# Gated recurrence, normalisation and top-4 mixture of experts with shared expert

A Trainium2 kernel in raw Bass, and a series of changes to it. Each change is traced through the code, then its result is given.

The kernel walks 4096 tokens in eight steps of `TT` = 512: the TensorEngine forms the decay and input products in `psA`, ScalarE applies the activations, and the normalised rows `y` are turned through `psC` to compute gate logits. VectorE takes the four largest logits per token, and ranks computed on the TensorEngine help assign each chosen row a place in a DRAM buffer. Shared and routed feed-forward blocks of 256 or 384 rows follow, with values and weights held as float16 high and low parts, products summed in `psA` and `psB`, and transposing DMAs from SP filling the `xb` slots. Every engine runs its own instruction stream, and named counting semaphores order all traffic between engines and DMAs. Some counters are seeded by GpSimd so that the first turns find their slots free.

## The inputs

The reference program's inputs, by name, type and shape:

~~~text
L0_attn_x: float32 [2, 2048, 256]
L0_attn_Wd: float32 [256, 256]
L0_attn_bd: float32 [256]
L0_attn_Wi: float32 [256, 256]
L0_attn_bi: float32 [256]
L0_attn_gamma: float32 [256]
L0_attn_beta: float32 [256]
L0_ffn_Wg: float32 [8, 256]
L0_ffn_routing_bias: float32 [8]
L0_ffn_W1: float32 [8, 682, 256]
L0_ffn_W2: float32 [8, 682, 256]
L0_ffn_W3: float32 [8, 256, 682]
L0_ffn_Ws1: float32 [682, 256]
L0_ffn_Ws2: float32 [682, 256]
L0_ffn_Ws3: float32 [256, 682]
~~~

## The kernel

This version passes the check below. Parts that the changes do not touch are left out, as marked.

~~~python
from contextlib import ExitStack
import numpy as np
import concourse.bass as bass
from concourse import mybir
P = 128
ALU = mybir.AluOpType
ACT = mybir.ActivationFunctionType
F32 = mybir.dt.float32
F16 = mybir.dt.float16
U32 = mybir.dt.uint32
AX_X = mybir.AxisListType.X
I32 = mybir.dt.int32
LN_EPS = 1e-5
TT = 512
JT = TT // P
TB = 256
JB = TB // P
TL = 384
JL = TL // P
XS = 16.0
WS = 64.0
def dims(H, D):
    full = H // P
    rem = H - full * P
    return full, rem, D // P
class Tally:
    def __init__(self, eng, sem, per_turn=0, turn=0):
        self.eng, self.sem, self.base, self.n = eng, sem, turn * per_turn, 0
    def add(self, ins):
        self.n += 1
        return ins.then_inc(self.sem, 1)
    def wait(self):
        self.eng.wait_ge(self.sem, self.base + self.n)
def build(nc, xT, x_tok, small, wpack, out):
    E1 = wpack.shape[0]
    E = E1 - 1
    K = 4
    N, D = x_tok.shape
    B = 2
    H = 682
    FC, REM, KD = dims(H, D)
    NC = FC + 1
    NT = N // P
    NSTEP = N // TT
    AHEAD = 2
    EARLY = NSTEP - AHEAD
    NS = N // TB
    S1 = 9
    SA = S1 * JB // JL
    assert SA * JL == S1 * JB
    S2 = NS - S1
    NR = (K * N // P + 2 * E) // JB
    MW = KD * (2 * FC + 1) * P
    DW = NC * D
    HVS = 4
    SLOTS = 3
    GS = 3
    FLIGHT = 3
    FIELD_BITS = 7
    FIELD = 1 << FIELD_BITS
    R2 = 64
    Q = 32
    QV = REM - Q
    MIXED = [(0, Q + 2 * QV), (R2, R2 + Q)]
    BIG = 32768.0
    GW = E + K
    CHOSEN = 3.0e38
    PAST = -3.0e38
    EARLY_TILES = NT - JT
    EARLY_CHOSEN = 8
    OG, OB, OR, OC, OGW = 0, D, 2 * D, 2 * D + E, 2 * D + E + 4
    OW = OGW + KD * E
    SM = OW + 2 * KD * D
    NG = K * N // P + 2 * E
    LOADS = 16 * (JL + 1)
    TAIL_BANK = 3
    assert small.shape[1] == SM and KD == 2 and B == 2 and JB == 2 and NG * P < BIG
    assert HVS == 4 and NC == 6
    assert NT < FIELD and NR < FIELD and (NG + 1) * FIELD ** 2 < 1 << 24
    OWN = [[], [0, 1], [2], [3], [4], [5], [6]]
    EXTRA = [0, 2, 2, 3, 2, 0, 0]
    assert OWN[-1]
    assert len(EXTRA) == S2 and sum(EXTRA) == S1 and sorted(sum(OWN, [])) == list(range(S2))
    RW = D + E
    xs = nc.dram_tensor("rows_by_place", [NG * P, RW], F32, kind="Internal").ap()
    xs_values = xs[:, 0:D].bitcast(F16)
    ctx = ExitStack()
    with ctx:
        def sb(name, shape, dt):
            return ctx.enter_context(nc.sbuf_tensor(name, shape, dt))
        def sem(name):
            return ctx.enter_context(nc.semaphore(name))
        sm = sb("sm", [P, SM], F32)
        ident = sb("ident", [P, P], F32)
        tri = sb("tri", [P, P], F16)
        ones = sb("ones", [P, P], F16)
        zeros = sb("zeros", [P, RW], F32)
        y_sum = sb("y_sum", [P, NT, RW], F32)
        y = y_sum[:, :, 0:D]
        y_rows = sb("y_rows", [P, NT, RW], F32)
        y_values = y_rows[:, :, 0:D].bitcast(F16)
        y_hl = y_values.rearrange("p n (s d) -> p n s d", s=2)
        y_weights = y_rows[:, :, D:RW]
        work = sb("work", [P, 13, KD * TT], F32)
        def kt(n):
            return work[:, n, :].rearrange("p (k t) -> p k t", k=KD)
        def jd(n):
            return work[:, n, :].rearrange("p (j d) -> p j d", j=JT)
        xt, dec, inj, st, u, zr = ([v(2 * n + b) for b in range(B)]
                                   for n, v in enumerate((kt, kt, kt, kt, jd, jd)))
        yT = kt(12)
        SETW = (MW + DW) // (KD * TT) + 1
        assert 2 * SETW <= 10
# ... lines 114 to 116 left out
        start_state = sb("start_state", [P, 1], F32)
        half_beta = sb("half_beta", [P, D], F32)
        stat1 = [sb(f"stat1{b}", [P, JT, 3], F32) for b in range(B)]
        stat2 = [sb(f"stat2{b}", [P, JT, 3], F32) for b in range(B)]
        ve = sb("ve", [P, JT], F32)
        rs1 = [sb(f"rs1{b}", [P, JT], F32) for b in range(B)]
        rs2 = [sb(f"rs2{b}", [P, JT], F32) for b in range(B)]
        nm2 = sb("nm2", [P, JT], F32)
        nb2 = [sb(f"nb2{b}", [P, JT], F32) for b in range(B)]
        gate_room = sb("gate_room", [P, NT, GW], F32)
        gate = gate_room[:, :, 0:E]
        chosen = sb("chosen", [P, NT, GW], F32)
        top = sb("top", [P, NT, 8], F32)
        best = sb("best", [P, NT, 8], F32)
        ex = sb("ex", [P, NT, E], F32)
        es = sb("es", [P, NT], F32)
        iota_r = sb("iota_r", [P, JB], F32)
        mask_h = sb("mask_h", [P, NT, E], F16)
        seg = sb("seg", [P, E, NT], F32)
# ... lines 136 to 149 left out
        def weight_set(flat):
            return (flat[:, 0:2 * MW].rearrange("p (s n) -> p s n", s=2),
                    flat[:, 2 * MW:2 * (MW + DW)].rearrange("p (s n) -> p s n", s=2))
# ... lines 153 to 155 left out
        SH = 2
# ... lines 157 to 169 left out
        psA = ctx.enter_context(nc.psum_tensor("psA", [P, 4, 512], F32))
        psB = ctx.enter_context(nc.psum_tensor("psB", [P, 2, 512], F32))
        psC = ctx.enter_context(nc.psum_tensor("psC", [P, 2, 512], F32))
# ... lines 173 to 198 left out
        moments2_ready = sem("moments2_ready")
        rstd1_ready = sem("rstd1_ready")
        rstd2_ready = sem("rstd2_ready")
        first_normed = sem("first_normed")
        y_ready = sem("y_ready")
        y_high_ready = sem("y_high_ready")
        y_low_ready = sem("y_low_ready")
        yT_ready = sem("yT_ready")
        yT_turned = sem("yT_turned")
        logits_summed = sem("logits_summed")
        logits_ready = sem("logits_ready")
        shifted_ready = sem("shifted_ready")
        exps_ready = sem("exps_ready")
        early_steps = sem("early_steps")
        route_steps = sem("route_steps")
        mask_ready = sem("mask_ready")
        ranks_ready = sem("ranks_ready")
        blocks_ready = sem("blocks_ready")
        places_ready = sem("places_ready")
        pad_places_ready = sem("pad_places_ready")
        payload_ready = sem("payload_ready")
        scattered = [[sem(f"scattered{k}_{i}") for i in range(FLIGHT if k == 0 else 2)] for k in range(K)]
        pads_written = [sem(f"pads_written{e}") for e in range(E)]
        weight_set_ready = sem("weight_set_ready")
        first_high_ready = sem("first_high_ready")
        first_low_ready = sem("first_low_ready")
        rows_marked = sem("rows_marked")
        sets_free = sem("sets_free")
        xb_loaded = sem("xb_loaded")
        spare_filled = sem("spare_filled")
        up_ready = sem("up_ready")
        silu_ready = sem("silu_ready")
        gated_ready = sem("gated_ready")
        gated_high_ready = sem("gated_high_ready")
        high_doubled = sem("high_doubled")
        gated_low_ready = sem("gated_low_ready")
        down_ready = sem("down_ready")
        down_read = sem("down_read")
        rows_stored = sem("rows_stored")
# ... lines 238 to 246 left out
        def two_groups(rows):
            return rows.rearrange("p j d -> p d j")
        def pair_stats(stats, q):
            return stats[:, JB * q:JB * (q + 1), :].rearrange("p j c -> p (j c)")
        def chunk_bank(c, T):
            return c % HVS if T <= TB else 2 * (c % 2)
        def second_product(c, T):
            bank = chunk_bank(c, T)
            return psA[:, bank, TB:TB + T] if T <= TB else psA[:, bank + 1, 0:T]
        def down_sum(j):
            return psB[:, j, 0:D] if j < JB else psA[:, TAIL_BANK, 0:D]
        def gated_rows(g, c, r, end, T):
            if isinstance(g, int) and g < 2 or c % SLOTS == 0:
                return g32[r:end, c % SLOTS, 0:T]
            return psC[r:end, c % SLOTS - 1, 0:T]
# ... lines 262 to 268 left out
        HALF = 2 * KD * P
        wdi = sm[:, OW:SM].rearrange("p (m w k e) -> p m w k e", m=KD, w=2, k=KD)
        NCONST = 13
        WARM = 10
        BRIDGE = 6
        steps = range(NSTEP)
        MP = MW // 4
        pieces = [(a * MP, MP) for a in range(4)] + [(MW, DW // 2), (MW + DW // 2, DW // 2)]
        UP_PIECES = 4
        def parts_of(w, a, m):
            return [(wa[w][:, i, a:a + m] if a < MW else w3[w][:, i, a - MW:a - MW + m]) for i in range(2)]
        def whole(a, m):
            return m if a + m < MW + DW else m - D
        LOW_ORDER = [*range(0, NSTEP, B), *range(1, NSTEP, B)]
        def low_rank(s):
            return LOW_ORDER.index(s) + 1
        def step_of(n):
            return B * (n % (NT // B) // JT) + n // (NT // B)
        def tok(s):
            return (s % B) * (N // B) + s // B * TT
        def counted(eng, sem_, value):
            eng.wait_ge(sem_, value)
            eng.sem_inc(passed, 1)
        def one_row(ap, t):
            return ap[:, bass.ds(t, 1), :].rearrange("p a d -> p (a d)")
        def one(ap, t):
            return ap[:, bass.ds(t, 1), :].rearrange("p a d -> p (a d)")
        moves_rows = (nc.sync, nc.scalar)
        def expert_row(eng, e):
            word = eng.value_load(blocks[0:1, bass.ds(e, 1)], min_val=1, max_val=(NG + 1) * FIELD ** 2 - 1)
            groups = eng.snap(word & (FIELD - 1), min_val=1, max_val=NT)
            first = eng.snap((word >> FIELD_BITS) & (FIELD - 1), min_val=0, max_val=NR)
            group = eng.snap(word >> (2 * FIELD_BITS), min_val=0, max_val=NG) if eng in moves_rows else None
            return eng.snap(groups >> 1), eng.snap(groups & 1), first, group
        def pair_rows(eng, p):
# ... lines 304 to 309 left out
            return [(eng.snap(n[0] >> 1), eng.snap(n[0] & 1), first, None),
                    (eng.snap(n[1] >> 1), eng.snap(n[1] & 1), eng.snap(first + ((n[0] + 1) >> 1)), None)]
        def early_slot(i):
            return 4 + (SA - i) % 2
        def late_slot(i):
            return (i - S1) % 2
# ... lines 316 to 318 left out
            def rows_from(n):
                return None if group is None else group + JB * n
# ... lines 321 to 328 left out
        def blocks_until(eng, e):
            full, odd, first, _ = expert_row(eng, e)
            return eng.snap(eng.snap(first + full) + odd)
        FINISH = [[S1 + q for q in OWN[i]] + list(range(sum(EXTRA[:i]), sum(EXTRA[:i + 1]))) for i in range(S2)]
        LOTS = [i for i in range(S2) if FINISH[i]]
        POOL_LOT = len(LOTS) - 2
        ORDER = []
# ... lines 336 to 346 left out
        def _(sp):
            def load_wdi(m):
                sp.dma_start(sm[:, OW + m * HALF:OW + (m + 1) * HALF], small[:, OW + m * HALF:OW + (m + 1) * HALF])\
                    .then_inc(wdi_loaded[m], 16)
            load_wdi(0)
            spare = K * N
            def fill_spare():
                sp.wait_ge(consts_ready, NCONST)
                sp.dma_start(xs[spare:NG * P, :].rearrange("(n p) d -> p n d", p=P),
                             zeros[:, :].unsqueeze(1).to_broadcast([P, NG - spare // P, RW])).then_inc(spare_filled, 16)
            def room_for(b):
                if not isinstance(b, int):
                    counted(sp, xb_loaded, LOADS * b)
                    counted(sp, up_ready, NC * (b - 1))
                    return
                if b > 0:
                    sp.wait_ge(xb_loaded, LOADS * b)
                if b > 1:
                    sp.wait_ge(up_ready, NC * (b - 1))
            def load_shared(b, n, J, slot):
                room_for(b)
                for j in range(J):
                    sp.dma_start_transpose(out=xb[slot][:, :, j * P:(j + 1) * P],
                                           in_=one_row(y_values, n + j)).then_inc(xb_loaded, 16)
                sp.sem_inc(xb_loaded, LOADS - 16 * J)
            def load_ahead(i):
                sp.wait_ge(y_low_ready, max(low_rank(step_of(n)) for n in range(JL * i, JL * (i + 1))))
                load_shared(i, JL * i, JL, early_slot(i))
            def load_turned(s):
                if s >= B:
                    sp.wait_ge(products_ready, 4 * (s - B) + 4)
                sp.dma_start(xt[s % B], xT[:, :, tok(s):tok(s) + TT]).then_inc(xT_loaded[s % B], 16)
            def load_residual(s):
                sp.dma_start(u[s], x_tok[tok(s):tok(s) + TT, :].rearrange("(j p) d -> p j d", p=P))\
                    .then_inc(first_x_loaded[s], 16)
# ... lines 382 to 394 left out
            for s in steps:
                if B <= s + 1 < NSTEP:
                    fill_residual(s + 1)
                if s + AHEAD + 1 < NSTEP:
                    load_turned(s + AHEAD + 1)
                if s == 1:
                    fill_spare()
                if s == EARLY:
                    load_ahead(0)
            for i in range(1, SA):
                load_ahead(i)
            sp.wait_ge(blocks_ready, 1)
            def load_rows(T, b, group, slot):
                room_for(SA + b)
                J = T // P
                for j in range(J):
                    r0 = nc.s_assert_within(sp.snap((group + j) * P), 0, (NG - 1) * P)
                    sp.dma_start_transpose(out=xb[slot][:, :, j * P:(j + 1) * P], in_=xs_values[bass.ds(r0, P), :])\
                        .then_inc(xb_loaded, 16)
                if J < JL:
                    sp.sem_inc(xb_loaded, LOADS - 16 * (J + 1))
                counted(sp, down_read, SA + b)
                r0 = nc.s_assert_within(sp.snap(group * P), 0, (NG - J) * P)
                sp.dma_start(row_weights[slot][:, :, :],
                             xs[bass.ds(r0, T), D:RW].rearrange("(j p) e -> p j e", p=P)).then_inc(xb_loaded, 16)
            for e in range(E):
                row = expert_row(sp, e)
                if e < K:
                    for i, landed in enumerate(scattered[e]):
                        sp.wait_ge(landed, 16 * len(range(i, NT, len(scattered[e]))))
                sp.wait_ge(pads_written[e], 16 * JB)
                expert_blocks(sp, e % 2, row, load_rows)
            r = blocks_until(sp, E - 1)
            for i in range(S1, NS):
                load_shared(r + SA + (i - S1), JB * i, JB, late_slot(i))
        @block.gpsimd
        def _(pool):
            pool.memset(zeros[:, :], 0.0).then_inc(consts_ready, 1)
            pool.memset(ones[:, :], 1.0).then_inc(consts_ready, 1)
            pool.memset(ident[:, :], 0.0).then_inc(bases_written, 1)
            pool.memset(tri[:, :], 1.0).then_inc(bases_written, 1)
            pool.memset(seg[:, :, :], 1.0).then_inc(bases_written, 1)
            pool.wait_ge(bases_written, 3)
            pool.affine_select(out=ident[:, :], in_=ident[:, :], compare_op=ALU.not_equal, fill=1.0, base=0,
                               pattern=[[-1, P]], channel_multiplier=1).then_inc(consts_ready, 1)
            pool.affine_select(out=tri[:, :], in_=tri[:, :], compare_op=ALU.is_gt, fill=0.0, base=0,
# ... lines 441 to 444 left out
            pool.memset(start_state[:, :], 0.0).then_inc(consts_ready, 1)
            pool.memset(y_sum[:, :, D:RW], 0.0).then_inc(consts_ready, 1)
            pool.memset(g_hi[:, :, :], 0.0).then_inc(consts_ready, 1)
            pool.memset(gate_room[:, :, E:GW], PAST).then_inc(consts_ready, 1)
            pool.memset(best[:, :, K:8], PAST).then_inc(consts_ready, 1)
            pool.iota(iota_r[:, :], pattern=[[P, JB]], base=0, channel_multiplier=1,
                      allow_small_or_imprecise_dtypes=True).then_inc(consts_ready, 1)
            pool.sem_inc(down_read, 1)
            pool.sem_inc(gated_ready, HVS)
            pool.sem_inc(gated_low_ready, SLOTS)
            pool.sem_inc(rows_stored, 16)
            pool.wait_ge(small_loaded, 16)
            pool.wait_ge(consts_ready, NCONST)
            t = Tally(pool, pool_steps)
            def rstd1(s):
                b = s % B
                pool.wait_ge(moments1_ready, s + 1)
                t.add(pool.tensor_scalar(ve[:, :], stat1[b][:, :, 2], 4.0 / D, 4.0 * LN_EPS, ALU.mult, ALU.add))
                t.wait()
                pool.tensor_tensor(rs1[b][:, :], ve[:, :], neg_half[:, 0:JT], ALU.pow).then_inc(rstd1_ready, 1)
            def rstd2(s):
# ... lines 466 to 476 left out
            def add_x(s):
                b = s % B
                pool.wait_ge(u_filled[b], 16 * (s // B))
                pool.dma_start(u[b], x_tok[tok(s):tok(s) + TT, :].rearrange("(j p) d -> p j d", p=P),
                               accum_op=ALU.add).then_inc(x_loaded[b], 16)
            def add_beta(s):
                pool.wait_ge(first_x_loaded[s], 16)
                pool.tensor_tensor(u[s], u[s], half_beta[:, :].unsqueeze(1).to_broadcast([P, JT, D]), ALU.add)\
                    .then_inc(residual_ready, 1)
            def fetch(n):
                pool.dma_start(stage[:, :], wpack[n]).then_inc(weights_loaded, 16)
            def high_part(t, w, a, m):
                t.add(pool.tensor_scalar(parts_of(w, a, m)[0], stage[:, a:a + m], WS, 1.0, ALU.mult, ALU.mult))
                t.add(pool.tensor_scalar(stage[:, a:a + m], stage[:, a:a + m], WS, 1.0, ALU.mult, ALU.mult))
# ... lines 491 to 529 left out
            def conversion(n):
                return Tally(pool, convert_steps, 3 * len(pieces) + 3, n - 2)
            def convert(n, w):
                t = conversion(n)
                for i in range(2 * len(pieces)):
                    convert_step(t, n, w, i)
            pool.wait_ge(products_ready, 4 * NSTEP)
            pool.wait_ge(states_turned, 2 * NSTEP)
            pool.wait_ge(first_normed, NSTEP)
            pool.sem_inc(sets_free, 1)
            pool.wait_ge(rows_marked, 8)
# ... lines 541 to 580 left out
            def second_beside(n):
                if n == 17:
                    pool.wait_ge(first_low_ready, len(pieces) + len(MIXED))
                    fetch(2)
                second(n)
            def first_pads(n):
                if n == NT - JB:
                    pool.wait_ge(pad_places_ready, 1)
                    pad_rows(0)
# ... lines 590 to 612 left out
            def combine(k):
                if k == 0:
                    pool.wait_ge(down_read, SA + 1)
                order = range(NT) if k < K - 1 else [n for q in ORDER for n in range(q * JB, (q + 1) * JB)]
                for n in order:
                    gather(k, n)
# ... lines 619 to 645 left out
        def _(act):
# ... lines 647 to 651 left out
            def acts(s, ms=range(KD)):
                b = s % B
                if s >= B:
                    act.wait_ge(states_ready, 2 * (s - B) + 2)
                for m in ms:
                    act.wait_ge(products_ready, 4 * s + 2 * m + 1)
                    act.activation(dec[b][:, m, :], psA[:, 2 * m, :], ACT.Sigmoid, bias=bd[:, m:m + 1])\
                        .then_inc(products_read, 1)
                    act.wait_ge(products_ready, 4 * s + 2 * m + 2)
                    act.activation(inj[b][:, m, :], psA[:, 2 * m + 1, :], ACT.Identity, bias=bi[:, m:m + 1])\
                        .then_inc(products_read, 1)
            def normed(s):
                b = s % B
                g0 = tok(s) // P
                act.wait_ge(rstd2_ready, s + 1)
                for j in range(JT):
                    last = act.activation(y[:, g0 + j, :], zr[b][:, j, :], ACT.Identity,
                                          scale=rs2[b][:, j:j + 1], bias=nb2[b][:, j:j + 1])
                last.then_inc(y_ready, 1)
                act.wait_ge(y_ready, s + 1)
                act.activation(y_hl[:, g0:g0 + JT, 0, :], y[:, g0:g0 + JT, :], ACT.Copy, scale=XS)\
                    .then_inc(y_high_ready, 1)
            def turned(s):
                act.wait_ge(yT_turned, s + 1)
                act.activation(yT, psC[:, :, :], ACT.Copy).then_inc(yT_ready, 1)
            def shared_high(i):
                a, m = pieces[i]
                if i == 0:
                    act.wait_ge(weights_loaded, 16)
                act.activation(parts_of(SH, a, m)[0], stage[:, a:a + m], ACT.Copy, scale=WS)\
                    .then_inc(shared_high_ready, 1)
            for s in range(AHEAD):
                acts(s)
            for s in steps:
                if s:
                    normed(s - 1)
                if s + AHEAD < NSTEP:
                    acts(s + AHEAD, [0])
                if s:
                    turned(s - 1)
                if s + AHEAD < NSTEP:
                    acts(s + AHEAD, [1])
                if s < len(pieces):
                    shared_high(s)
            def last_rows():
                normed(NSTEP - 1)
                turned(NSTEP - 1)
            def ffn_block(g, T=TB, ahead=None, beside=None):
                def silu(c):
                    act.wait_ge(up_ready, NC * g + c + 1)
                    act.wait_ge(gated_ready, NC * g + c + 1 - SLOTS + HVS)
                    n = P if c < FC else R2
                    r0 = 0 if c < FC else R2
                    act.activation(sil[r0:r0 + n, c % SLOTS, 0:T], psA[0:n, chunk_bank(c, T), 0:T], ACT.Silu,
                                   scale=1.0 / (XS * WS)).then_inc(silu_ready, 1)
                def high(c):
                    act.wait_ge(gated_ready, NC * g + c + 1 + HVS)
                    n = P if c < FC else R2
                    act.activation(g_hi[0:n, c, 0:T], gated_rows(g, c, 0, n, T), ACT.Copy).then_inc(gated_high_ready, 1)
                    if c == FC:
                        act.wait_ge(gated_high_ready, NC * g + c + 1)
                        act.activation(g_hi[R2 + Q:P, c, 0:T], g_hi[0:Q, c, 0:T], ACT.Copy).then_inc(high_doubled, 1)
                first = 2 if ahead else 1
                for c in range(first):
                    silu(c)
                if ahead:
                    ahead()
                for c in range(first, NC):
                    if beside:
                        beside(c - 1)
                    if ahead:
                        high(c - first)
                        silu(c)
                    else:
                        silu(c)
                        high(c - first)
                for c in range(NC - first, NC):
                    high(c)
            def expert_rows(e, T, b, group, slot):
                ffn_block(b + SA, T)
                act.wait_ge(xb_loaded, LOADS * (b + SA) + LOADS)
                act.wait_ge(down_ready, b + SA + 1)
                act.wait_ge(rows_stored, 16 * b + 16)
                J = T // P
                for j in range(J):
                    last = act.activation(eb[:, j, :], down_sum(j), ACT.Copy,
                                          scale=row_weights[slot][:, j, e:e + 1])
                last.then_inc(down_read, 1)
                act.wait_ge(down_read, b + SA + 2)
                r0 = nc.s_assert_within(act.snap(group * P), 0, (NG - J) * P)
                act.dma_start(xs[bass.ds(r0, T), 0:D].rearrange("(j p) d -> p j d", p=P), eb[:, 0:J, :])\
                    .then_inc(rows_stored, 16)
            def first_high(i):
                a, m = pieces[i]
                if i == 0:
                    act.wait_ge(weights_loaded, 32)
                    act.wait_ge(states_ready, 2 * NSTEP)
                act.activation(parts_of(0, a, m)[0], stage[:, a:a + m], ACT.Copy, scale=WS)\
                    .then_inc(first_high_ready, 1)
            ffn_block(0, TL, ahead=last_rows)
            ffn_block(1, TL)
            act.wait_ge(shifted_ready, 1)
            act.activation(ex[:, :, :], ex[:, :, :], ACT.Exp).then_inc(exps_ready, 1)
# ... lines 755 to 773 left out
            BESIDE = 3
# ... lines 775 to 811 left out
        def _(pe):
            def products(s, ms=range(KD)):
# ... lines 814 to 816 left out
                for m in ms:
                    if s == 0:
                        pe.wait_ge(wdi_loaded[m], 16)
                    if s == 0 and m == 0:
# ... lines 821 to 824 left out
                        for w in range(2):
                            for k in range(1, KD):
                                last = pe.matmul(psA[:, w, :], wdi[:, 0, w, k, :], xt[0][:, k, :],
                                                 start=False, stop=(k == KD - 1))
                            last.then_inc(products_ready, 1)
                        continue
                    for w in range(2):
# ... lines 832 to 834 left out
                        for k in range(KD):
                            last = pe.matmul(psA[:, q, :], wdi[:, m, w, k, :], xt[b][:, k, :],
                                             start=(k == 0), stop=(k == KD - 1))
                        last.then_inc(products_ready, 1)
            def states(s):
                b = s % B
                pe.wait_ge(states_ready, 2 * s + 2)
                for h in range(2):
                    if s:
                        pe.wait_ge(states_read, 2 * (s - 1) + h + 1)
                    for j in range(2):
                        for m in range(KD):
                            t0 = (2 * h + j) * P
                            last = pe.transpose(psB[:, h, j * D + m * P:j * D + (m + 1) * P],
                                                st[b][:, m, t0:t0 + P], ident[:, :])
                    last.then_inc(states_turned, 1)
            def y_turned(s):
                g0 = tok(s) // P
                if s:
                    pe.wait_ge(logits_ready, s)
                if s >= EARLY - 1:
                    for _ in range(BRIDGE):
                        pe.matmul(psC[:, 0, :], ones[:, :], zeros[:, 0:D].bitcast(F16), start=True, stop=True)
                pe.wait_ge(y_ready, s + 1)
                for k in range(KD):
                    for j in range(JT):
                        last = pe.transpose(psC[:, k, j * P:(j + 1) * P], y[:, g0 + j, k * P:(k + 1) * P], ident[:, :])
                last.then_inc(yT_turned, 1)
            def gates(s):
                pe.wait_ge(yT_ready, s + 1)
                for j in range(JT):
                    for k in range(KD):
                        last = pe.matmul(psC[:, 0, j * E:(j + 1) * E], yT[:, k, j * P:(j + 1) * P],
                                         wg[:, k * E:(k + 1) * E], start=(k == 0), stop=(k == KD - 1))
                last.then_inc(logits_summed, 1)
            def ranks():
                pe.wait_ge(mask_ready, 1)
                m = mask_h[:, :, :].rearrange("p t e -> p (t e)")
                pe.matmul(psC[:, 1, 0:NT * E], tri[:, :], m, start=True, stop=True)
                pe.matmul(psC[:, 1, NT * E:2 * NT * E], ones[:, :], m, start=True, stop=True).then_inc(ranks_ready, 1)
            def up(w, g, chunks, T=TB, slot=0, beside=None):
                W = wa[w][:, :, :].rearrange("p s (k c n) -> p s k c n", k=KD, n=P)
                def side(dst, ci):
                    for k in range(KD):
                        for n, (ws, xs_) in enumerate([(0, 0), (0, 1), (1, 0)]):
                            last = pe.matmul(dst, W[:, ws, k, ci, :], xb[slot][:, KD * xs_ + k, 0:T],
                                             start=(k == 0 and n == 0), stop=(k == KD - 1 and n == 2))
                    return last
                pe.wait_ge(xb_loaded, LOADS * g + LOADS)
                for c in chunks:
                    if T <= TB:
                        before = c - 4 if c >= 4 else (c + 4 if c + 4 < NC else c) - NC
                    else:
                        before = c - 2 if c >= 2 else (-1 if c == 0 else TAIL_BANK - NC)
                    pe.wait_ge(gated_ready, NC * g + before + 1 + HVS)
                    if c == (TAIL_BANK if T <= TB else TAIL_BANK // 2):
                        pe.wait_ge(down_read, g + 1)
                    last = side(psA[:, chunk_bank(c, T), 0:T], 2 * c)
                    if c < FC:
                        last = side(second_product(c, T), 2 * c + 1)
                    last.then_inc(up_ready, 1)
                    if beside:
                        beside(c)
            def down(w, g, T=TB):
                W3 = w3[w][:, :, :].rearrange("p s (c d) -> p s c d", d=D)
                for c in range(NC):
                    pe.wait_ge(gated_low_ready, NC * g + c + 1 + SLOTS)
                    if c == FC:
                        pe.wait_ge(high_doubled, g + 1)
                    for j in range(T // P):
                        o = down_sum(j)
                        if c < FC:
                            for n, (a, ws) in enumerate([(g_hi, 0), (g_hi, 1), (g_lo, 0)]):
                                pe.matmul(o, a[:, c, j * P:(j + 1) * P], W3[:, ws, c, :],
                                          start=(c == 0 and n == 0), stop=False)
                        else:
                            last = pe.matmul(o, g_hi[:, c, j * P:(j + 1) * P], W3[:, 1, c, :], start=False, stop=True)
                last.then_inc(down_ready, 1)
            def ffn_block(w, g, T=TB, slot=0, between=None, beside=None):
                up(w, g, range(NC), T, slot, beside)
                if between:
                    between()
                down(w, g, T)
            def row_regs(name):
                return nc.alloc_registers(name, engines=[pe.engine])
# ... lines 920 to 925 left out
            def load_pair(p):
                nc.regs_mov(pair_words[p],
                            pe.value_load(pairs[0:1, p:p + 1], min_val=1, max_val=(NT + 1) * FIELD ** 2 - 1))
# ... lines 929 to 951 left out
            def expert_turns(w, beside):
# ... lines 953 to 960 left out
                with pe.If_ne(odd_of[w][pe.engine], 0):
                    past = pe.snap(past_of[w], donate=True, min_val=SA, max_val=SA + NR)
                    ffn_block(w, past, TL, 4 + w, beside=beside)
            pe.wait_ge(consts_ready, 2)
            for _ in range(WARM):
                pe.matmul(psC[:, 0, :], ones[:, :], zeros[:, 0:D].bitcast(F16), start=True, stop=True)
            products(0)
            products(1, [0])
# ... lines 969 to 972 left out
            for s in steps:
                if s == EARLY:
                    pe.wait_ge(products_read, 4 * NSTEP)
                if s + AHEAD < NSTEP:
                    products(s + AHEAD, [0])
                if s:
                    y_turned(s - 1)
                if s + AHEAD < NSTEP:
                    products(s + AHEAD, [1])
                if s == EARLY:
                    pe.wait_ge(shared_low_ready, UP_PIECES)
                if s >= EARLY:
                    up(SH, 0, [s - EARLY], TL, early_slot(0))
                if s:
                    gates(s - 1)
                if s + 1 < NSTEP:
                    states(s + 1)
            y_turned(NSTEP - 1)
            up(SH, 0, [2], TL, early_slot(0))
            gates(NSTEP - 1)
            up(SH, 0, [3, 4, 5], TL, early_slot(0))
            pe.wait_ge(states_read, 2 * NSTEP)
            pe.wait_ge(shared_low_ready, len(pieces) + len(MIXED))
            down(SH, 0, TL)
            pe.wait_ge(logits_ready, NSTEP)
            ffn_block(SH, 1, TL, early_slot(1), between=ranks)
            def read_sizes(c):
                if c == 0:
                    pe.wait_ge(blocks_ready, 1)
                    for regs in (first_of[1], past_of[1], odd_of[1]):
                        nc.regs_mov(regs, SA)
                if c < E // 2:
                    load_pair(c)
                if c > 0:
                    read_first(pair_words[0], c - 1)
            assert E // 2 <= NC
            for g in range(2, SA):
                ffn_block(SH, g, TL, early_slot(g), beside=read_sizes if g == SA - 1 else None)
            pe.wait_ge(first_low_ready, len(pieces) + len(MIXED))
            pe.sem_inc(weight_set_ready, 1)
            with pe.Fori(0, E // 2) as p:
                counted(pe, weight_set_ready, 2 * p + 1)
                expert_turns(0, lambda c: read_second(pair_words[0], c))
                counted(pe, weight_set_ready, 2 * p + 2)
                expert_turns(1, lambda c: read_first(pair_words[1], c))
                for p0 in range(E // 2 - 1):
# ... lines 1019 to 1024 left out
        def _(dve):
# ... lines 1026 to 1080 left out
            def low_rows(s):
                g0 = tok(s) // P
                dve.wait_ge(y_high_ready, s + 1)
                dve.scalar_tensor_tensor(y_hl[:, g0:g0 + JT, 1, :], y[:, g0:g0 + JT, :], XS,
                                         y_hl[:, g0:g0 + JT, 0, :], ALU.mult, ALU.subtract).then_inc(y_low_ready, 1)
            def low_half(s, h):
                g0 = tok(s) // P + JB * h
                dve.wait_ge(y_high_ready, s + 1)
                ins = dve.scalar_tensor_tensor(y_hl[:, g0:g0 + JB, 1, :], y[:, g0:g0 + JB, :], XS,
                                               y_hl[:, g0:g0 + JB, 0, :], ALU.mult, ALU.subtract)
                if h:
                    ins.then_inc(y_low_ready, 1)
            def shared_low(i):
                a, m = pieces[i]
                hi, lo = parts_of(SH, a, m)
                dve.wait_ge(shared_high_ready, i + 1)
                full = whole(a, m)
                dve.scalar_tensor_tensor(lo, stage[:, a:a + m], WS, hi, ALU.mult, ALU.subtract)\
                    .then_inc(shared_low_ready, 1)
                if full < m:
                    dve.wait_ge(shared_low_ready, i + 1)
                    for r, end in MIXED:
                        dve.tensor_copy(lo[r:end, full:m], hi[r:end, full:m]).then_inc(shared_low_ready, 1)
            def logits(s):
                g0 = tok(s) // P
                dve.wait_ge(logits_summed, s + 1)
                dve.tensor_tensor(gate[:, g0:g0 + JT, :], psC[:, 0, 0:JT * E].rearrange("p (t e) -> p t e", e=E),
                                  rb.unsqueeze(1).to_broadcast([P, JT, E]), ALU.add).then_inc(logits_ready, 1)
            ngroup, turns, nblock, upto, b_upto, start, limit, tail = (cnt[:, n, :] for n in range(8))
            flat = "p e t -> p (e t)"
            def largest(lo, hi):
                for n in range(lo, hi):
                    ins = dve.max(top[:, n, :], gate[:, n, :])
                t.add(ins)
                t.wait()
                t.add(dve.tensor_copy(best[:, lo:hi, 0:K], top[:, lo:hi, 0:K]))
                t.wait()
            def choose(lo, hi):
                for n in range(lo, hi):
                    ins = dve.match_replace(chosen[:, n, :], best[:, n, :], gate_room[:, n, :], CHOSEN)
                t.add(ins)
            def chosen_early():
                dve.wait_ge(logits_ready, NSTEP - 1)
                largest(0, EARLY_TILES)
                choose(0, EARLY_CHOSEN)
            def chosen_late():
                dve.wait_ge(logits_ready, NSTEP)
                largest(EARLY_TILES, NT)
                choose(EARLY_CHOSEN, NT)
# ... lines 1130 to 1132 left out
            def shift():
                dve.tensor_tensor(ex[:, :, :], gate[:, :, :], top[:, :, 0:1].to_broadcast([P, NT, E]), ALU.subtract)\
                    .then_inc(shifted_ready, 1)
            def weigh():
# ... lines 1137 to 1199 left out
            def largest_keys(lo, hi):
                for n in range(lo, hi):
                    ins = dve.max(top[:, n, :], key[:, n, :])
                t.add(ins)
            def places():
                t.wait()
                dve.tensor_scalar(place[:, :, :], top[:, :, 0:K].rearrange("p t k -> p k t"), -1.0, BIG,
                                  ALU.mult, ALU.add).then_inc(places_ready, 1)
# ... lines 1208 to 1232 left out
            def ffn_block(g, T=TB, beside=None):
                def gated(c):
                    dve.wait_ge(gated_low_ready, NC * g + c + 1)
                    dve.wait_ge(silu_ready, NC * g + c + 1)
                    r0, n = (0, P) if c < FC else (R2, R2)
                    src = second_product(c, T) if c < FC else psA[R2:P, chunk_bank(c, T), 0:T]
                    dve.scalar_tensor_tensor(gated_rows(g, c, 0, n, T), src, 1.0 / (XS * WS),
                                             sil[r0:r0 + n, c % SLOTS, 0:T], ALU.mult, ALU.mult).then_inc(gated_ready, 1)
                def low(c):
                    dve.wait_ge(gated_high_ready, NC * g + c + 1)
                    if c < FC:
                        rows = [(g_lo[:, c, 0:T], 0, P)]
                    else:
                        rows = [(g_hi[R2:R2 + Q, c, 0:T], 0, Q), (g_hi[Q:REM, c, 0:T], Q, REM)]
                    for dst, r, end in rows:
                        last = dve.tensor_tensor(dst, gated_rows(g, c, r, end, T), g_hi[r:end, c, 0:T], ALU.subtract)
                    last.then_inc(gated_low_ready, 1)
                for c in range(NC):
                    gated(c)
                    if beside:
                        beside(c)
                    if c:
                        low(c - 1)
                low(NC - 1)
                if beside:
                    beside(NC)
            def add_shared(g, tiles):
                dve.wait_ge(down_ready, g + 1)
                for j, n in enumerate(tiles):
                    ins = dve.scalar_tensor_tensor(one(y, n), down_sum(j), 1.0 / WS, one(y, n), ALU.mult, ALU.add)
                ins.then_inc(down_read, 1)
# ... lines 1264 to 1316 left out
            def ahead_tiles(g):
                return range(JL * g, JL * (g + 1))
# ... lines 1319 to 1368 left out
            def gathered(q):
                for m in range((K - 1) * NT + JB * q, (K - 1) * NT + JB * (q + 1)):
                    dve.wait_ge(rows_gathered[m % GS], 16 * (m // GS + 1))
# ... lines 1372 to 1393 left out
def pack(a):
    x = np.asarray(a["L0_attn_x"])
    B, T, D = x.shape
    x_tok = np.ascontiguousarray(x.reshape(B * T, D))
    xT = np.ascontiguousarray(x_tok.T.reshape(D // P, P, B * T).transpose(1, 0, 2))
    def cols(v):
        return np.asarray(v).reshape(D // P, P).T
    def rows(m):
        m = np.asarray(m)
        return m.reshape(D // P, P, -1).transpose(1, 0, 2).reshape(P, -1)
# ... lines 1404 to 1412 left out
    FC, REM, KD = dims(H, D)
# ... lines 1414 to 1429 left out
def kernel(**inputs):
# ... lines 1431 to 1434 left out
    args = [nc.dram_tensor(n, v.shape, mybir.dt.from_np(v.dtype), kind="ExternalInput").ap()
            for n, v in arrays.items()]
    out = nc.dram_tensor("out", arrays["x_tok"].shape, F32, kind="ExternalOutput").ap()
# ... lines 1438 to 1441 left out
~~~

## The check

Each version is built for the chip and then run in the instruction-level simulator with its race detector on. The run must end, and the outputs must be finite and agree with the reference within bounds. A version can fail by a data race (a PSUM bank conflict among them), a semaphore race, a deadlock, NaN or inf, wrong values, a read of memory that it has not written, or a refusal by the build. The simulator fills memory that was never written with NaN and refuses most reads of bytes that still belong to an earlier tile.

## Change 1, to the kernel above

~~~diff
--- before.py
+++ after.py
@@ -72,7 +72,7 @@
     OW = OGW + KD * E
     SM = OW + 2 * KD * D
     NG = K * N // P + 2 * E
-    LOADS = 16 * (JL + 1)
+    LOADS = 16 * JL
     TAIL_BANK = 3
     assert small.shape[1] == SM and KD == 2 and B == 2 and JB == 2 and NG * P < BIG
     assert HVS == 4 and NC == 6
@@ -225,6 +225,7 @@
         rows_marked = sem("rows_marked")
         sets_free = sem("sets_free")
         xb_loaded = sem("xb_loaded")
+        row_weights_loaded = sem("row_weights_loaded")
         spare_filled = sem("spare_filled")
         up_ready = sem("up_ready")
         silu_ready = sem("silu_ready")
@@ -368,7 +369,8 @@
                 for j in range(J):
                     sp.dma_start_transpose(out=xb[slot][:, :, j * P:(j + 1) * P],
                                            in_=one_row(y_values, n + j)).then_inc(xb_loaded, 16)
-                sp.sem_inc(xb_loaded, LOADS - 16 * J)
+                if J < JL:
+                    sp.sem_inc(xb_loaded, LOADS - 16 * J)
             def load_ahead(i):
                 sp.wait_ge(y_low_ready, max(low_rank(step_of(n)) for n in range(JL * i, JL * (i + 1))))
                 load_shared(i, JL * i, JL, early_slot(i))
@@ -412,11 +414,12 @@
                     sp.dma_start_transpose(out=xb[slot][:, :, j * P:(j + 1) * P], in_=xs_values[bass.ds(r0, P), :])\
                         .then_inc(xb_loaded, 16)
                 if J < JL:
-                    sp.sem_inc(xb_loaded, LOADS - 16 * (J + 1))
+                    sp.sem_inc(xb_loaded, LOADS - 16 * J)
                 counted(sp, down_read, SA + b)
+                counted(sp, row_weights_loaded, 16 * b + 16)
                 r0 = nc.s_assert_within(sp.snap(group * P), 0, (NG - J) * P)
                 sp.dma_start(row_weights[slot][:, :, :],
-                             xs[bass.ds(r0, T), D:RW].rearrange("(j p) e -> p j e", p=P)).then_inc(xb_loaded, 16)
+                             xs[bass.ds(r0, T), D:RW].rearrange("(j p) e -> p j e", p=P)).then_inc(row_weights_loaded, 16)
             for e in range(E):
                 row = expert_row(sp, e)
                 if e < K:
@@ -453,6 +456,7 @@
             pool.sem_inc(gated_ready, HVS)
             pool.sem_inc(gated_low_ready, SLOTS)
             pool.sem_inc(rows_stored, 16)
+            pool.sem_inc(row_weights_loaded, 16)
             pool.wait_ge(small_loaded, 16)
             pool.wait_ge(consts_ready, NCONST)
             t = Tally(pool, pool_steps)
@@ -729,7 +733,7 @@
                     high(c)
             def expert_rows(e, T, b, group, slot):
                 ffn_block(b + SA, T)
-                act.wait_ge(xb_loaded, LOADS * (b + SA) + LOADS)
+                act.wait_ge(row_weights_loaded, 16 * b + 32)
                 act.wait_ge(down_ready, b + SA + 1)
                 act.wait_ge(rows_stored, 16 * b + 16)
                 J = T // P
~~~

The change gives the `row_weights` load its own semaphore, `row_weights_loaded`, and lowers `LOADS` to the transposes of one block. Two things are to be checked: whether `xb_loaded` rises by exactly `LOADS` per block in `load_shared` and `load_rows` for either `J`, and whether `row_weights_loaded` at `16 * b + 32` implies that block `b`'s `row_weights[slot]` has fully landed.

With `LOADS = 16 * JL` one block is worth 48. Each of the `J` transposes in `load_shared` and `load_rows` adds 16. At `J` = 3 that makes 48 and `if J < JL:` skips the top-up; at `J` = 2 it makes 32, and `LOADS - 16 * J` adds 16. `room_for(b)` holds block b's increments until the count is `LOADS * b`, so `pe.wait_ge(xb_loaded, LOADS * g + LOADS)` is reachable and is met only when all of block g has landed.

`row_weights_loaded` is seeded with 16 by GpSimd, and each load adds 16. Before load b, SP waits for `16 * b + 16`, the seed plus loads 0 to b - 1, so one load is in flight at a time. The Trainium skill's page "DMA: Bandwidth & Descriptors" states that only the full 16 means all data landed. At `16 * b + 32` load b is complete, and load b + 1 cannot contribute, because SP waits for that value first.

`counted(sp, down_read, SA + b)`, with its seed of 1, needs no expert block after b - 2, so ScalarE's wait in block b closes no circle. ScalarE's store into `xs` loses its own wait on `xb_loaded`, but `act.wait_ge(down_ready, b + SA + 1)` still puts it after the TensorEngine's wait for that block's transposes.

Verdict: it passes the check.

Result: the version passed the check.

## Change 2, to the kernel above

~~~diff
--- before.py
+++ after.py
@@ -1104,7 +1104,8 @@
             def logits(s):
                 g0 = tok(s) // P
                 dve.wait_ge(logits_summed, s + 1)
-                dve.tensor_tensor(gate[:, g0:g0 + JT, :], psC[:, 0, 0:JT * E].rearrange("p (t e) -> p t e", e=E),
+                dve.tensor_tensor(gate[:, g0:g0 + JT, :],
+                                  psC[:, 1, 0:P].rearrange("p (t q) -> p t q", q=Q)[:, :, 0:E],
                                   rb.unsqueeze(1).to_broadcast([P, JT, E]), ALU.add).then_inc(logits_ready, 1)
             ngroup, turns, nblock, upto, b_upto, start, limit, tail = (cnt[:, n, :] for n in range(8))
             flat = "p e t -> p (e t)"
~~~

The change makes `logits` on the Vector engine read bank 1 of `psC`, in four groups spaced `Q` columns apart, instead of the first `JT * E` columns of bank 0. Two things are to be checked: whether those columns of `psC[:, 1, 0:P]` hold the gate sums when `logits_summed` reaches `s + 1`, and whether no engine writes that bank before `logits_ready` rises.

`y_turned(s)` fills both banks: `psC[:, k, j * P:(j + 1) * P]` receives the transpose of `y[:, g0 + j, k * P:(k + 1) * P]`. With k = 1 and j = 0, `psC[:, 1, 0:P]` holds features 128 to 255 on partitions and the tokens of tile `g0` on columns. `gates(s)` then writes only `psC[:, 0, j * E:(j + 1) * E]`, and its last matmul raises `logits_summed`. At that count bank 1 holds no gate sum. The new view gives `gate[p, g0 + t, e]` feature 128 + p of token 32t + e, plus `rb`; the sum for token p of tile t is never read.

The bank is stable meanwhile. The next TensorEngine writer, `y_turned(s + 1)`, first waits for `logits_ready` at s + 1. `ranks` and all blocks with g of 2 or more, in which `gated_rows` uses `psC`, follow `pe.wait_ge(logits_ready, NSTEP)`. ScalarE's `turned` only reads `psC`.

The read therefore races with no write, and its values are finite and unrelated to the gate. `largest` and `shift` use them as logits, so tokens get wrong experts and wrong weights.

Verdict: it gives wrong values.

Result: the version gave wrong values.

~~~text
output 0 (2, 2048, 256): relative error 6.542e-01 (under 2e-2 is asked for); farthest at (0, 871, 138): 1.3038721084594727 for -2.9834096431732178
~~~

## Change 3, to the kernel above

This one passes the check and is taken as given; later changes start from it.

~~~diff
--- before.py
+++ after.py
@@ -123,6 +123,7 @@
         rs2 = [sb(f"rs2{b}", [P, JT], F32) for b in range(B)]
         nm2 = sb("nm2", [P, JT], F32)
         nb2 = [sb(f"nb2{b}", [P, JT], F32) for b in range(B)]
+        logit_rows = sb("logit_rows", [P, P], F32)
         gate_room = sb("gate_room", [P, NT, GW], F32)
         gate = gate_room[:, :, 0:E]
         chosen = sb("chosen", [P, NT, GW], F32)
@@ -205,6 +206,8 @@
         y_low_ready = sem("y_low_ready")
         yT_ready = sem("yT_ready")
         yT_turned = sem("yT_turned")
+        logits_in_rows = sem("logits_in_rows")
+        logits_copied = sem("logits_copied")
         logits_summed = sem("logits_summed")
         logits_ready = sem("logits_ready")
         shifted_ready = sem("shifted_ready")
@@ -674,6 +677,11 @@
             def turned(s):
                 act.wait_ge(yT_turned, s + 1)
                 act.activation(yT, psC[:, :, :], ACT.Copy).then_inc(yT_ready, 1)
+            def copy_logits(s):
+                act.wait_ge(logits_in_rows, s + 1)
+                if s:
+                    act.wait_ge(logits_summed, s)
+                act.activation(logit_rows[:, :], psC[:, 0, 0:P], ACT.Copy).then_inc(logits_copied, 1)
             def shared_high(i):
                 a, m = pieces[i]
                 if i == 0:
@@ -691,11 +699,14 @@
                     turned(s - 1)
                 if s + AHEAD < NSTEP:
                     acts(s + AHEAD, [1])
+                if s:
+                    copy_logits(s - 1)
                 if s < len(pieces):
                     shared_high(s)
             def last_rows():
                 normed(NSTEP - 1)
                 turned(NSTEP - 1)
+                copy_logits(NSTEP - 1)
             def ffn_block(g, T=TB, ahead=None, beside=None):
                 def silu(c):
                     act.wait_ge(up_ready, NC * g + c + 1)
@@ -862,11 +873,14 @@
                 last.then_inc(yT_turned, 1)
             def gates(s):
                 pe.wait_ge(yT_ready, s + 1)
-                for j in range(JT):
-                    for k in range(KD):
-                        last = pe.matmul(psC[:, 0, j * E:(j + 1) * E], yT[:, k, j * P:(j + 1) * P],
-                                         wg[:, k * E:(k + 1) * E], start=(k == 0), stop=(k == KD - 1))
-                last.then_inc(logits_summed, 1)
+                for k in range(KD):
+                    for j in range(JT):
+                        last = pe.matmul(psC[Q * j:Q * j + E, 0, 0:P], wg[:, k * E:(k + 1) * E],
+                                         yT[:, k, j * P:(j + 1) * P], start=(k == 0), stop=(k == KD - 1))
+                last.then_inc(logits_in_rows, 1)
+            def logits_turned(s):
+                pe.wait_ge(logits_copied, s + 1)
+                pe.transpose(psC[:, 1, 0:P], logit_rows[:, :], ident[:, :]).then_inc(logits_summed, 1)
             def ranks():
                 pe.wait_ge(mask_ready, 1)
                 m = mask_h[:, :, :].rearrange("p t e -> p (t e)")
@@ -987,10 +1001,14 @@
                     gates(s - 1)
                 if s + 1 < NSTEP:
                     states(s + 1)
+                if s:
+                    logits_turned(s - 1)
             y_turned(NSTEP - 1)
             up(SH, 0, [2], TL, early_slot(0))
             gates(NSTEP - 1)
-            up(SH, 0, [3, 4, 5], TL, early_slot(0))
+            up(SH, 0, [3], TL, early_slot(0))
+            logits_turned(NSTEP - 1)
+            up(SH, 0, [4, 5], TL, early_slot(0))
             pe.wait_ge(states_read, 2 * NSTEP)
             pe.wait_ge(shared_low_ready, len(pieces) + len(MIXED))
             down(SH, 0, TL)
@@ -1104,7 +1122,8 @@
             def logits(s):
                 g0 = tok(s) // P
                 dve.wait_ge(logits_summed, s + 1)
-                dve.tensor_tensor(gate[:, g0:g0 + JT, :], psC[:, 0, 0:JT * E].rearrange("p (t e) -> p t e", e=E),
+                dve.tensor_tensor(gate[:, g0:g0 + JT, :],
+                                  psC[:, 1, 0:P].rearrange("p (t q) -> p t q", q=Q)[:, :, 0:E],
                                   rb.unsqueeze(1).to_broadcast([P, JT, E]), ALU.add).then_inc(logits_ready, 1)
             ngroup, turns, nblock, upto, b_upto, start, limit, tail = (cnt[:, n, :] for n in range(8))
             flat = "p e t -> p (e t)"
~~~

## Change 4, on top of change 3

~~~diff
--- before.py
+++ after.py
@@ -1122,8 +1122,7 @@
             def logits(s):
                 g0 = tok(s) // P
                 dve.wait_ge(logits_summed, s + 1)
-                dve.tensor_tensor(gate[:, g0:g0 + JT, :],
-                                  psC[:, 1, 0:P].rearrange("p (t q) -> p t q", q=Q)[:, :, 0:E],
+                dve.tensor_tensor(gate[:, g0:g0 + JT, :], psC[:, 0, 0:JT * E].rearrange("p (t e) -> p t e", e=E),
                                   rb.unsqueeze(1).to_broadcast([P, JT, E]), ALU.add).then_inc(logits_ready, 1)
             ngroup, turns, nblock, upto, b_upto, start, limit, tail = (cnt[:, n, :] for n in range(8))
             flat = "p e t -> p (e t)"
~~~

The change points the read in `logits` back at the first `JT * E` columns of `psC` bank 0, leaving `gates`, `copy_logits` and `logits_turned` as they are. Two things are to be checked: whether `psC[:, 0, 0:JT * E]` holds logits with tokens on partitions when `logits_summed` reaches `s + 1`, and whether bank 0 stays unwritten from then until `logits_ready` rises.

In the version it starts from, `gates(s)` writes `psC[Q * j:Q * j + E, 0, 0:P]` with `wg` stationary: partition 32j + i holds expert i, and column c is token c of tile j. The remaining 32 - E partitions of each quadrant keep the features that `y_turned(s)` put there, since the Trainium skill's PSUM page says bytes a matmul does not write keep their data. `logits_turned(s)` writes the form with tokens on partitions into `psC[:, 1, 0:P]`, and that transpose raises `logits_summed`. Bank 0 never receives that form.

So `gate[p, g0 + t, e]` takes column t * E + e of bank 0. On partition 32j + i this is expert i's score for token t * E + e of tile j; on the other partitions it is a feature of `y`. What belongs there is expert e's score for token p of tile t.

Bank 0 does stay unwritten. `y_turned(s + 1)`, its `BRIDGE` matmuls included, waits for `logits_ready` at s + 1, and `copy_logits` only reads. The read races with no write, but `largest` and `shift` pick experts and weights from misplaced numbers, so the output is wrong.

Verdict: it gives wrong values.

Result: the version gave wrong values.

~~~text
output 0 (2, 2048, 256): relative error 6.722e-01 (under 2e-2 is asked for); farthest at (1, 1376, 18): 3.7354137897491455 for -0.32781699299812317
~~~
